# A change to a kernel

A Trainium2 kernel in raw Bass. Each change is traced through the code before it is run; then its result is given, and at the end why.

## The inputs

From the reference program:

~~~python
kernel_name = 'mk_decoder_postln_d4_seqx_r4_2b7e84'
~~~

The reference program's inputs, by name, type and shape:

~~~text
x: float32 [4, 512, 512]
ctx_512: float32 [4, 512, 128]
L0_attn_slope_rate: float32 [16, 1, 1]
L0_attn_W_qkvu: float32 [2048, 512]
L0_attn_W_out: float32 [512, 512]
L0_ffn_gate_w: float32 [512, 8]
L0_ffn_up_w: float32 [512, 2048]
L0_ffn_down_w: float32 [2048, 512]
L0_ffn_expert_weight: float32 [512, 512]
L0_ffn_ln_gamma: float32 [512]
L0_ffn_ln_beta: float32 [512]
L1_attn_qkv_w: float32 [16, 48]
L1_attn_conv_w0: float32 [8, 1, 3, 3]
L1_attn_conv_b0: float32 [8]
L1_attn_conv_w1: float32 [8, 1, 3, 3]
L1_attn_conv_b1: float32 [8]
L1_attn_proj_w: float32 [16, 16]
L1_attn_proj_b: float32 [16]
L1_attn_ln_w: float32 [16]
L1_attn_ln_b: float32 [16]
L1_xattn_Wq: float32 [128, 128]
L1_xattn_Wk: float32 [128, 128]
L1_xattn_gamma_raw: float32 []
L1_ffn_w_gate: float32 [2048, 512]
L1_ffn_w_up: float32 [2048, 512]
L1_ffn_w_down: float32 [512, 2048]
L2_attn_WQ_w: float32 [512, 512]
L2_attn_WQ_b: float32 [512]
L2_attn_WK_w: float32 [512, 512]
L2_attn_WK_b: float32 [512]
L2_attn_WV_w: float32 [512, 512]
L2_attn_WV_b: float32 [512]
L2_attn_WO_w: float32 [512, 512]
L2_attn_WO_b: float32 [512]
L2_xattn_Wq: float32 [512, 512]
L2_xattn_Wkv_expand: float32 [1024, 128]
L2_xattn_Wout: float32 [512, 512]
L2_ffn_gate_weight: float32 [64, 512]
L2_ffn_w_gate: float32 [64, 512, 192]
L2_ffn_w_up: float32 [64, 512, 192]
L2_ffn_w_down: float32 [64, 192, 512]
L3_attn_Wq: float32 [512, 512]
L3_attn_bq: float32 [512]
L3_attn_Wk: float32 [512, 512]
L3_attn_bk: float32 [512]
L3_attn_Wv: float32 [512, 512]
L3_attn_bv: float32 [512]
L3_attn_Wc: float32 [512, 512]
L3_attn_bc: float32 [512]
L3_xattn_W_k: float32 [128, 128]
L3_xattn_b_k: float32 [128]
L3_xattn_ln_gamma: float32 [512]
L3_xattn_ln_beta: float32 [512]
L3_ffn_w1: float32 [2048, 512]
L3_ffn_b1: float32 [2048]
L3_ffn_w2: float32 [512, 2048]
L3_ffn_b2: float32 [512]
~~~

## The kernel

This version passes the check below. Parts that the changes do not touch are left out, as marked.

~~~python
import numpy as np
import concourse.bass as bass
from concourse import mybir
F32 = mybir.dt.float32
BF16 = mybir.dt.bfloat16
F32R = mybir.dt.float32r
U32 = mybir.dt.uint32
I32 = mybir.dt.int32
ALU = mybir.AluOpType
ACT = mybir.ActivationFunctionType
AX = mybir.AxisListType
P = 128
# ... lines 13 to 62 left out
    def start(self, by, out, in_, *key, **kw):
        i, turn = self.n % len(self.sems), self.n // len(self.sems)
        self.n += 1
        if turn:
            if by.met.get(self.sems[i].name, 0) < 16 * turn:
                by.met[self.sems[i].name] = 16 * turn
                by.queue.wait_ge(self.sems[i], 16 * turn)
        by.queue.dma_start(out, in_, **kw).then_inc(self.sems[i], 16)
        self.counted["dma", self.stage, key] = i, 16 * turn + 16
# ... lines 72 to 93 left out
class K:
    def __init__(self, nc, ins, out, counted):
        self.nc, self.ins, self.out = nc, ins, out
# ... lines 97 to 100 left out
        self.sp = Engine(nc, "sp", nc.sync, counted)
        self.dma = Transfers(nc, 24, counted)
# ... lines 103 to 153 left out
        self.dma.stage = label
# ... lines 155 to 161 left out
    def start(self):
        nc, dma, sp, dve, pool = self.nc, self.dma, self.sp, self.dve, self.pool
        self.X = self.alloc([NT, D])
        self.idf = self.alloc([P])
        self.idb = self.alloc([P], BF16)
        self.mq = self.alloc([P], BF16)
        self.mk = self.alloc([P], BF16)
        self.nhalf = self.alloc([32])
        self.st = self.alloc([4, 8])
        self.mv = self.alloc([4, 4])
        self.zb = [self.alloc([D]) for _ in range(4)]
        self.thr = self.alloc([NT])
        self.bsc = self.alloc([8])
        self.mex, self.mrow = self.alloc([2, 3]), self.alloc([2])
        self.base = self.off
        for e in (self.pe, self.act, dve, pool):
            e.begin("start")
        dma.stage = "start"
        self.stages.append("start")
        tmp = self.view(self.base, [3, P])
        dma.start(sp, self.idf, self.ins["c_ident"], "ident")
        dma.start(sp, tmp, self.ins["c_masks"], "masks")
        self.load_x(0)
        dve.wait_ge(dma, "masks")
        nc.vector.tensor_copy(self.idb, tmp[:, 0, :]).then_inc(*dve.done("idb"))
        nc.vector.tensor_copy(self.mq, tmp[:, 1, :]).then_inc(*dve.done("mq"))
        nc.vector.tensor_copy(self.mk, tmp[:, 2, :]).then_inc(*dve.done("mk"))
        nc.gpsimd.memset(self.nhalf, -0.5).then_inc(*pool.done("nhalf"))
    def load_x(self, b):
        self.dma.start(self.sp, self.X[:, 4 * b:4 * b + 4, :], self.ins["x"][b].rearrange("(t p) d -> p t d", p=P), "x", b)
# ... lines 192 to 219 left out
            t = self.tr(b[:, kk, :], self.X[:, i, kk * P:(kk + 1) * P])
        t.then_inc(*self.pe.done("xt", i))
def similarity_parts(k):
    o = k.W - 5000
    k.tCT, k.tW = k.view(o, [4, 512]), k.view(o + 2048, [2, P])
    k.tQK = [k.view(o + 2304 + 512 * j, [512]) for j in range(2)]
    k.tSS = [k.view(o + 3328 + 512 * j, [512]) for j in range(2)]
    k.tw = k.view(o + 4352, [512])
    k.tm8 = k.view(o + 4864, [8])
SIM = 1.0 / (float(np.sqrt(np.float32(32))) * 4)
TICKS = 19
def thresholds_pe(k, ring):
    pe, act, dve, dma = k.pe, k.act, k.dve, k.dma
    for n in range(NT + 1):
        if n < NT:
            b = n // 4
            if n % 4 == 0:
                for j in range(2):
                    r = ring().take("tqk", b, j, by=((act, "tqk", b, j),))
                    pe.wait_ge(dma, "t_ctx", stage="l0attn")
                    pe.wait_ge(dma, "t_w", stage="l0attn")
                    k.mm(r, k.tW[:, j, :], k.tCT[:, b, :], True, True).then_inc(*pe.done("tqk", b, j))
            r = ring().take("ts", n, by=((act, "ts", n),))
            pe.wait_ge(act, "tqk", b, 1, stage=k.thr_stage(4 * b))
            k.mm(r, k.tQK[0][:, n % 4 * P:n % 4 * P + P], k.tQK[1], True, True).then_inc(*pe.done("ts", n))
        if n:
            for j in range(TICKS):
                yield
def thresholds_act(k, ring):
    nc, pe, act, dve = k.nc, k.pe, k.act, k.dve
    for n in range(NT + 1):
        if n < NT:
            b = n // 4
            if n % 4 == 0:
                for j in range(2):
                    act.wait_ge(pe, "tqk", b, j)
                    if b:
                        act.wait_ge(pe, "ts", n - 1, stage=k.thr_stage(n - 1))
                    nc.scalar.activation(k.tQK[j], ring().of("tqk", b, j), ACT.Copy, scale=SIM if j == 0 else 1.0).then_inc(
                        *act.done("tqk", b, j))
            act.wait_ge(pe, "ts", n)
            if n >= 2:
                act.wait_ge(dve, "tfree", n - 2, stage=k.thr_stage(n - 1))
            nc.scalar.activation(k.tSS[n % 2], ring().of("ts", n), ACT.Copy).then_inc(*act.done("ts", n))
        if n:
            for j in range(TICKS):
                yield
def thresholds_dve(k, ring):
    nc, act, dve = k.nc, k.act, k.dve
    for n in range(NT):
        s = k.tSS[n % 2]
        dve.wait_ge(act, "ts", n, stage=k.thr_stage(n))
        dve.settle()
        nc.vector.max(k.tm8, s).then_inc(*dve.done())
        for j in range(TICKS):
            dve.settle()
            nc.vector.match_replace(k.tw, k.tm8, k.tw if j else s, -3.0e38).then_inc(*(dve.done() if j else dve.done("tfree", n)))
            dve.settle()
            nc.vector.max(k.tm8, k.tw).then_inc(*dve.done())
            if j == TICKS - 1:
                dve.settle()
                nc.vector.tensor_copy(k.thr[:, n:n + 1], k.tm8[:, 0:1]).then_inc(*dve.done("thr", n))
            yield
def advance(part, steps):
    for _ in range(steps):
        next(part, None)
BIT_WEIGHTS = ("L1_ffn_w_gate", "L1_ffn_w_up", "L1_ffn_w_down")
def bits_place(k):
    k.bR, k.bO = [k.alloc([512]) for _ in range(3)], [k.alloc([512], BF16) for _ in range(2)]
    k.bpart, k.bones = k.alloc([16]), k.alloc([P])
    k.bD = k.nc.dram_tensor("bit_weights", [3, P, 8192], BF16, kind="Internal").ap()
def bits_sp(k):
    sp, dve, dma = k.sp, k.dve, k.dma
    def leave(g):
        n, c = divmod(g, 32)
        if g >= 0 and c >= 16:
            sp.wait_ge(dve, "bits", g)
            dma.start(sp, k.bD[n, :, 512 * (c - 16):512 * (c - 16) + 512], k.bO[g % 2], "bits out", g)
    for g in range(96):
        n, c = divmod(g, 32)
# ... lines 300 to 305 stand in the diff
    leave(95)
def bits_pe(k, ring):
    for n in range(3):
        for j in range(17):
            yield
        b = ring.take("bmean", n, by=((k.dve, "bmean", n),))
        k.pe.wait_ge(k.dve, "bsum", n)
        k.pe.wait_ge(k.pool, "bones")
        k.mm(b[:, 0:1], k.bones, k.bsc[:, n:n + 1], True, True).then_inc(*k.pe.done("bmean", n))
        for j in range(17):
            yield
def bits_dve(k, ring):
    nc, dve, dma = k.nc, k.dve, k.dma
    for n in range(3):
        for c in range(16):
            g = 32 * n + c
            dve.wait_ge(dma, "bits", g)
            nc.vector.tensor_reduce(k.bpart[:, c:c + 1], k.bR[g % 3], AX.X, ALU.add, apply_absolute_value=True).then_inc(
                *dve.done("bits", g))
            yield
        dve.settle()
        nc.vector.tensor_reduce(k.bsc[:, n:n + 1], k.bpart, AX.X, ALU.add).then_inc(*dve.done("bsum", n))
        yield
        dve.wait_ge(k.pe, "bmean", n)
        nc.vector.tensor_scalar(k.bsc[:, n:n + 1], ring.of("bmean", n)[:, 0:1], 1.0 / (2048 * 512), 1e-5, ALU.mult, ALU.max).then_inc(
            *dve.done("bmean", n))
        dve.wait_ge(dve, "bmean", n)
        nc.vector.reciprocal(k.bsc[:, 4 + n:5 + n], k.bsc[:, n:n + 1]).then_inc(*dve.done("brec", n))
        yield
        dve.wait_ge(dve, "brec", n)
        for c in range(16):
            g = 32 * n + 16 + c
            w, o = k.bR[g % 3], k.bO[g % 2]
            dve.wait_ge(dma, "bits", g)
            nc.vector.tensor_scalar(w, w, k.bsc[:, 4 + n:5 + n], 1.0, ALU.mult, ALU.min).then_inc(*dve.done("scaled", g))
            dve.wait_ge(dve, "scaled", g)
            nc.vector.tensor_scalar(w, w, -1.0, MAGIC, ALU.max, ALU.add).then_inc(*dve.done("rounded", g))
            dve.wait_ge(dve, "rounded", g)
            if c >= 2:
                dve.wait_ge(dma, "bits out", g - 2)
            nc.vector.tensor_scalar(o, w, MAGIC, None, ALU.subtract).then_inc(*dve.done("bits", g))
            yield
def l0_attn(k):
    nc, ins, pe, act, dve, pool, sp, dma = k.nc, k.ins, k.pe, k.act, k.dve, k.pool, k.sp, k.dma
    k.stage("l0attn")
    k.off = k.base
    WQ, WO = k.alloc([4, 2048]), k.alloc([4, 512])
    SQ, SK = k.alloc([4]), k.alloc([16])
    IO, DT, QD = k.alloc([3, P]), k.alloc([16, P]), k.alloc([4, P])
    KD, KD16, EB, BM, eb1 = k.alloc([512]), k.alloc([16]), k.alloc([4, P]), k.alloc([P]), k.alloc([4])
    R, S4, OB = k.banks(0, 3), k.banks(3, 4), k.banks(7, 1)
    XT, QT, KT = ([k.alloc([4, P]) for _ in range(2)] for _ in range(3))
    V, UT = ([k.alloc([4, P]) for _ in range(3)] for _ in range(2))
    QS, KS, O2, ON = ([k.alloc([4, P]) for _ in range(2)] for _ in range(4))
    PT = k.alloc([16, P])
    KV, KVt = k.alloc([4, P]), k.alloc([4, P])
    rs = k.alloc([NT, 4])
    bits_place(k)
    similarity_parts(k)
    assert k.off <= k.W - 5000
    k.ring = R
    k.thr_stage = lambda n: "l0attn" if n < 5 else "l0ffn"
    k.thr_parts = [f(k, lambda: k.ring) for f in (thresholds_pe, thresholds_act, thresholds_dve)]
    LAGS = (0, 1, 2, 3, 4)
    four = [slice(32 * g, 32 * g + 32) for g in range(4)]
    def loads():
# ... lines 372 to 394 stand in the diff
                    b = R.take(name, i, by=((act, name, i),))
                    pe.wait_ge(dma, "wq", j)
                    if name == "v":
                        for kk in range(4):
                            t = k.mm(b, XT[i % 2][:, kk, :], WQ[:, kk, 1024:1536], kk == 0, kk == 3)
                    else:
                        b = quad(b)
                        for m in range(4):
                            for kk in range(4):
                                t = k.mm(b[:, m, :], WQ[:, kk, 512 * j + P * m:512 * j + P * m + P], XT[i % 2][:, kk, :], kk == 0,
                                         kk == 3)
                    t.then_inc(*pe.done(name, i))
            elif s == 2:
                pe.wait_ge(act, "q", i)
                pe.wait_ge(act, "k", i)
                b = [quad(S4.take("s", i, g, by=((dve, "pt", i, g),))) for g in range(4)]
                for m in range(4):
                    for g in range(4):
                        t = k.mm(b[g][:, m, :], KT[i % 2][four[g], m, :], QT[i % 2][four[g], m, :], True, True)
                        if m == 3:
                            t.then_inc(*pe.done("s", i, g))
                b = quad(R.take("kn", i, by=((act, "kn", i),)))
                for m in range(4):
                    t = k.tr(b[:, m, :], KT[i % 2][:, m, :])
                t.then_inc(*pe.done("kn", i))
            elif s == 3:
                ob = quad(OB.take("o", i, by=((dve, "on", i),)))
                if i % 4:
                    pe.wait_ge(pool, "qs", i)
                    pe.wait_ge(*(pool, "kv", i - 1) if (i - 1) % 4 else (dve, "kvm", i - 1))
                    for m in range(4):
                        t = k.mm(ob[:, m, :], KV[:, m, :], QS[i % 2][:, m, :], m == 0, False)
                    t.then_inc(*pe.done("inter", i))
                if i % 4 != 3:
                    b = quad(R.take("kv", i, by=((dve, "kvm", i),)))
                    pe.wait_ge(pool, "ks", i)
                    pe.wait_ge(act, "v", i)
                    for m in range(4):
                        t = k.mm(b[:, m, :], KS[i % 2][:, m, :], V[i % 3][:, m, :], True, True)
                    t.then_inc(*pe.done("kv", i))
                pe.wait_ge(dve, "pt", i, 3)
                pe.wait_ge(act, "v", i)
                for m in range(4):
                    for g in range(4):
                        t = k.mm(ob[four[g], m, :], V[i % 3][:, m, four[g]], PT[:, 4 * m + g, :], i % 4 == 0 and m == 0, m == 3)
                t.then_inc(*pe.done("o", i))
            else:
                b = R.take("ss", i, by=((dve, "ms", i),))
                pe.wait_ge(pool, "ss", i)
                pe.wait_ge(pool, "bones")
                k.mm(b[:, 0:1], O2[i % 2][:, 0, :], k.bones[:, 0:1], True, True).then_inc(*pe.done("ss", i))
                b = R.take("y", i, by=((dve, "z", i),))
                pe.wait_ge(dve, "on", i)
                pe.wait_ge(dma, "wo")
                for kk in range(4):
                    t = k.mm(b, ON[i % 2][:, kk, :], WO[:, kk, :], kk == 0, kk == 3)
# ... lines 451 to 456 stand in the diff
        nc.scalar.activation(KD16, KD16, ACT.Exp).then_inc(*act.done("KD16"))
        nc.scalar.activation(eb1, eb1, ACT.Exp).then_inc(*act.done("eb1"))
        for s, i in skew(NT, LAGS):
            if s == 0:
# ... lines 461 to 467 stand in the diff
                act.wait_ge(pe, "q", i)
                nc.scalar.activation(QT[i % 2], quad(R.of("q", i)), ACT.Silu).then_inc(*act.done("q", i))
                act.wait_ge(pe, "k", i)
                nc.scalar.activation(KT[i % 2], quad(R.of("k", i)), ACT.Silu).then_inc(*act.done("k", i))
                act.wait_ge(pe, "v", i)
                act.wait_ge(pe, "o", i - 3)
                nc.scalar.activation(V[i % 3], quad(R.of("v", i)), ACT.Copy).then_inc(*act.done("v", i))
                act.wait_ge(pe, "u", i)
                act.wait_ge(dve, "on", i - 3)
                nc.scalar.activation(UT[i % 3], quad(R.of("u", i)), ACT.Copy).then_inc(*act.done("u", i))
            elif s == 2:
                act.wait_ge(pe, "kn", i)
                act.wait_ge(pe, "o", i - 2)
                nc.scalar.activation(KS[i % 2], quad(R.of("kn", i)), ACT.Copy).then_inc(*act.done("kn", i))
            elif s == 3:
                act.wait_ge(pe, "o", i)
                act.wait_ge(pe, "ss", i - 2)
                nc.scalar.activation(O2[i % 2], quad(OB.of("o", i)), ACT.Square).then_inc(*act.done("sq", i))
    def vector():
        part = k.thr_parts[2]
        bits = bits_dve(k, R)
        for name in ("slope_q", "slope_k", "c_iota", "c_block"):
            dve.wait_ge(dma, name)
        for h in range(16):
            nc.vector.tensor_scalar(DT[:, h, :], IO[:, 1, :], SK[:, h:h + 1], -1.0, ALU.mult, ALU.mult).then_inc(*dve.done())
        for m in range(4):
            nc.vector.tensor_scalar(QD[:, m, :], IO[:, 0, :], SQ[:, m:m + 1], -1.0, ALU.mult, ALU.mult).then_inc(*dve.done())
        nc.vector.tensor_scalar(KD16, SK, IO[:, 2, 0:1], -1.0, ALU.mult, ALU.mult).then_inc(*dve.done())
        nc.vector.tensor_scalar(eb1, SQ, -128.0, None, ALU.mult).then_inc(*dve.done("decays"))
        dve.wait_ge(act, "KD16")
        nc.vector.tensor_copy(KD.rearrange("p (h d) -> p h d", d=32), KD16.unsqueeze(2).to_broadcast([P, 16, 32])).then_inc(
            *dve.done("KD"))
        dve.wait_ge(act, "eb1")
        for m in range(4):
# ... lines 502 to 510 stand in the diff
                dve.wait_ge(act, "DT")
                dve.wait_ge(pe, "o", i - 1)
                for g in range(4):
                    dve.wait_ge(pe, "s", i, g)
                    nc.vector.tensor_tensor(pv[:, g], quad(S4.of("s", i, g)), dv[:, g], ALU.mult).then_inc(*dve.done("pt", i, g))
            elif s == 3:
                if i % 4 != 3:
                    dve.wait_ge(pe, "kv", i)
                    if i % 4 == 0:
                        dve.wait_ge(pe, "inter", i - 1)
                    elif i % 4 == 2:
                        dve.wait_ge(pool, "kv", i - 1)
                    nc.vector.tensor_tensor(KVt if i % 4 else KV, quad(R.of("kv", i)), mask, ALU.mult).then_inc(*dve.done("kvm", i))
                dve.wait_ge(act, "sq", i)
                dve.wait_ge(act, "u", i)
                dve.wait_ge(pe, "y", i - 2)
                nc.vector.tensor_tensor(ON[i % 2], quad(OB.of("o", i)), UT[i % 3], ALU.mult).then_inc(*dve.done("on", i))
            elif s == 4:
                dve.wait_ge(pe, "ss", i)
                nc.vector.tensor_scalar(rs[:, i, 1:2], R.of("ss", i)[:, 0:1], 1.0 / 512, 1e-6, ALU.mult, ALU.add).then_inc(
                    *dve.done("ms", i))
                dve.wait_ge(pe, "y", i)
                dve.wait_ge(pool, "rms", i)
                nc.vector.scalar_tensor_tensor(out=k.zb[i % 4], in0=R.of("y", i), scalar=rs[:, i, 2:3], in1=k.X[:, i, :],
                                               op0=ALU.mult, op1=ALU.add).then_inc(*dve.done("z", i))
                k.norm(i)
    def gpsimd():
        nc.gpsimd.memset(k.bones, 1.0).then_inc(*pool.done("bones"))
        for s, i in skew(NT, LAGS):
            if s == 2:
                pool.wait_ge(act, "q", i)
                pool.wait_ge(act, "QD")
                pool.wait_ge(pe, "o", i - 2)
                nc.gpsimd.tensor_tensor(QS[i % 2], QT[i % 2], QD, ALU.mult).then_inc(*pool.done("qs", i))
                pool.wait_ge(act, "kn", i)
                pool.wait_ge(dve, "KD")
                nc.gpsimd.tensor_tensor(KS[i % 2], KS[i % 2], quad(KD), ALU.mult).then_inc(*pool.done("ks", i))
            elif s == 3:
                if i % 4 in (1, 2):
                    pool.wait_ge(dve, "EB")
                    pool.wait_ge(dve, "kvm", i)
                    pool.wait_ge(pe, "inter", i)
                    nc.gpsimd.tensor_tensor(KV, KV, EB, ALU.mult).then_inc(*pool.done("kve", i))
                    pool.wait_ge(pool, "kve", i)
                    nc.gpsimd.tensor_tensor(KV, KV, KVt, ALU.add).then_inc(*pool.done("kv", i))
                pool.wait_ge(act, "sq", i)
                nc.gpsimd.tensor_tensor(O2[i % 2][:, 0:2, :], O2[i % 2][:, 0:2, :], O2[i % 2][:, 2:4, :], ALU.add).then_inc(
                    *pool.done("ss+", i))
                pool.wait_ge(pool, "ss+", i)
                nc.gpsimd.tensor_tensor(O2[i % 2][:, 0, :], O2[i % 2][:, 0, :], O2[i % 2][:, 1, :], ALU.add).then_inc(
                    *pool.done("ss", i))
            elif s == 4:
                pool.wait_ge(dve, "ms", i)
                nc.gpsimd.tensor_tensor(rs[:, i, 2:3], rs[:, i, 1:2], k.nhalf[:, 0:1], ALU.pow).then_inc(*pool.done("rms", i))
                k.norm_rstd(i)
    loads()
    tensor()
    scalar()
    vector()
    gpsimd()
def split3(k, key, parts, x, res):
    nc, dve = k.nc, k.dve
    nc.vector.tensor_copy(parts[0], x).then_inc(*dve.done(*key, "hi"))
    dve.wait_ge(dve, *key, "hi")
    nc.vector.tensor_tensor(res, x, parts[0], ALU.subtract).then_inc(*dve.done(*key, "r1"))
    dve.wait_ge(dve, *key, "r1")
    nc.vector.tensor_copy(parts[1], res).then_inc(*dve.done(*key, "mid"))
    dve.wait_ge(dve, *key, "mid")
    nc.vector.tensor_tensor(res, res, parts[1], ALU.subtract).then_inc(*dve.done(*key, "r2"))
    dve.wait_ge(dve, *key, "r2")
    nc.vector.tensor_copy(parts[2], res).then_inc(*dve.done(*key))
def l0_xattn(k):
    nc, ins, pe, act, dve, pool, sp, dma = k.nc, k.ins, k.pe, k.act, k.dve, k.pool, k.sp, k.dma
    k.stage("l0xattn")
    k.off = k.base
    CX = k.alloc([NT, P])
    KS = [k.alloc([8, 512], BF16) for _ in range(2)]
    VA = [k.alloc([4, 8, 32]) for _ in range(2)]
    kst = k.alloc([8, P], BF16)
    kres = k.alloc([P])
# ... lines 591 to 775 left out
    def gpsimd():
# ... lines 777 to 785 left out
        for what, i, j in order():
# ... lines 787 to 795 left out
            elif what == "qsplit":
                part = [qv[:, :, r, :] for r in range(6)]
# ... lines 798 to 802 left out
                nc.gpsimd.tensor_copy(part[0], sc).then_inc(*pool.done("qhi", i))
                pool.wait_ge(pool, "qhi", i)
                nc.gpsimd.tensor_tensor(res, sc, part[0], ALU.subtract).then_inc(*pool.done("qr1", i))
                nc.gpsimd.tensor_copy(part[1], part[0]).then_inc(*pool.done())
                nc.gpsimd.tensor_copy(part[4], part[0]).then_inc(*pool.done())
                pool.wait_ge(pool, "qr1", i)
                nc.gpsimd.tensor_copy(part[2], res).then_inc(*pool.done("qmid", i))
                pool.wait_ge(pool, "qmid", i)
                nc.gpsimd.tensor_tensor(res, res, part[2], ALU.subtract).then_inc(*pool.done("qr2", i))
                nc.gpsimd.tensor_copy(part[3], part[2]).then_inc(*pool.done())
                pool.wait_ge(pool, "qr2", i)
                nc.gpsimd.tensor_copy(part[5], res).then_inc(*pool.done("qparts", i))
# ... lines 815 to 821 left out
def l0_ffn(k):
    nc, ins, pe, act, dve, pool, sp, dma = k.nc, k.ins, k.pe, k.act, k.dve, k.pool, k.sp, k.dma
# ... lines 824 to 876 left out
    def tensor():
        for what, n in order():
# ... lines 879 to 901 left out
            elif what == "ticks":
                advance(k.thr_parts[0], n)
# ... lines 904 to 915 left out
    def scalar():
        for what, n in order():
# ... lines 918 to 930 left out
            elif what == "ticks":
                advance(k.thr_parts[1], n)
# ... lines 933 to 937 left out
    def vector():
        for what, n in order():
# ... lines 940 to 959 left out
            elif what == "ticks":
                advance(k.thr_parts[2], n)
# ... lines 962 to 985 left out
def l1_attn(k):
    nc, ins, pe, act, dve, pool, sp, dma = k.nc, k.ins, k.pe, k.act, k.dve, k.pool, k.sp, k.dma
# ... lines 988 to 1046 left out
    def loads():
        for e in (act, dve, pool, pe):
            sp.wait_ge(e, *{"act": ("yt", NJ - 1, 1), "dve": ("attn", NJ - 1), "pool": ("a2", NJ - 1), "pe": ("bt", NJ - 1, 1)}[e.name])
        for a, n in zip(k.l1_next, ("c_windows", "ctx_T", "L1_xattn_W", "L1_gamma")):
# ... lines 1051 to 1342 left out
def l1_xattn(k):
    nc, ins, pe, act, dve, pool, sp, dma = k.nc, k.ins, k.pe, k.act, k.dve, k.pool, k.sp, k.dma
# ... lines 1345 to 1371 left out
    def loads():
        dma.start(sp, k.HM, ins["c_hadamard"], "hm")
        for n, w in enumerate((k.WG, k.WU, k.WD)):
            dma.start(sp, w.rearrange("p a b -> p (a b)"), k.bD[n], "bits", n)
# ... lines 1376 to 1491 left out
    nc, ins, pe, act, dve, pool, sp, dma = k.nc, k.ins, k.pe, k.act, k.dve, k.pool, k.sp, k.dma
# ... lines 1493 to 1703 left out
    sp, dve, dma = k.sp, k.dve, k.dma
# ... lines 1705 to 1726 left out
    nc, dve, dma = k.nc, k.dve, k.dma
# ... lines 1728 to 1756 left out
def route_place(k, spare, pairs, wide, big):
    at = [0] * len(spare)
    def part(n, *shape):
# ... lines 1760 to 1762 left out
    k.rC = part(0, 354)
    k.rTRI = k.rC[:, 0:2 * P].rearrange("p (a b) -> p a b", a=2)
    k.rFIRST, k.rTOK, k.rIO = k.rC[:, 256:320], k.rC[:, 320:336], k.rC[:, 336:354]
    k.rsm, k.rS8, k.rT8, k.rIX = ([part(0, 8) for _ in range(2)] for _ in range(4))
    k.rPAY = [part(0, 8, 2) for _ in range(2)]
    k.rWR = part(1, 4, NE)
    k.rEE, k.rRW = ([part(1, NE) for _ in range(2)] for _ in range(2))
    k.rMM, k.rSC, k.rCU = ([part(2, NE) for _ in range(2)] for _ in range(3))
    k.rREST, k.rNZ = part(2, NE), part(2, NE)
    k.rPF, k.rEX = part(3, 3, NE), part(3, 2, 8).rearrange("p a (b c) -> p a b c", b=2)
# ... lines 1773 to 1779 left out
    pe, act, dve, dma = k.pe, k.act, k.dve, k.dma
# ... lines 1781 to 1824 left out
    nc, pe, act, dve, pool, dma = k.nc, k.pe, k.act, k.dve, k.pool, k.dma
# ... lines 1826 to 1888 left out
        nc.vector.tensor_copy(PF[:, 2, :], ring.of("before")[:, 0:NE]).then_inc(*dve.done("before"))
# ... lines 1890 to 1918 left out
    dve, pool, dma = k.dve, k.pool, k.dma
# ... lines 1920 to 1925 left out
def l2_attn(k):
    nc, ins, pe, act, dve, pool, sp, dma = k.nc, k.ins, k.pe, k.act, k.dve, k.pool, k.sp, k.dma
# ... lines 1928 to 1935 left out
    QT, KT, V, OT = ([k.alloc([4, 512]) for _ in range(2)] for _ in range(4))
# ... lines 1937 to 2010 left out
    def loads():
# ... lines 2012 to 2015 left out
        part = ternary_sp(k)
        for what, n in order():
            if what == "ternary":
                next(part, None)
# ... lines 2020 to 2034 left out
            elif (what, n) == ("k", 15):
                sp.wait_ge(pe, "k", 15)
                dma.start(sp, WK[:, 0, :], ins["L2_xattn_k"], "w_k", 1)
                for b in range(3):
                    dma.start(sp, CT[b], ins["ctx_T"][:, b, :], "ct", b)
            elif (what, n) == ("v", 15):
                sp.wait_ge(pe, "v", 15)
                dma.start(sp, WV[:, 0, :], ins["L2_xattn_v"], "w_v", 1)
                dma.start(sp, CT[3], ins["ctx_T"][:, 3, :], "ct", 3)
# ... lines 2044 to 2046 left out
    def tensor():
        part = ternary_pe(k, R)
        for what, n in order():
            b, u = divmod(n, 16)
            if what == "ternary":
                next(part, None) if n >= LOADED else None
# ... lines 2053 to 2155 left out
    def scalar():
        act.wait_ge(dma, "w_bq", 0)
        act.wait_ge(dma, "w_bk", 0)
        for what, n in order():
# ... lines 2160 to 2165 left out
            elif what in ("q", "k"):
# ... lines 2167 to 2169 left out
                to = (QT if what == "q" else KT)[b % 2][:, m, :]
                if b >= 4:
                    nc.scalar.activation(to, R.of(what, n), ACT.Copy).then_inc(*act.done(what, n))
                else:
                    nc.scalar.activation(to, R.of(what, n), ACT.Identity, bias=(BQ if what == "q" else BK)[:, m:m + 1]).then_inc(
# ... lines 2175 to 2189 left out
    def vector():
# ... lines 2191 to 2193 left out
        part = ternary_dve(k, R)
        for what, n in order():
            b, u = divmod(n, 16)
            if what == "ternary":
                next(part, None) if n >= LOADED else None
# ... lines 2199 to 2266 left out
def l3_attn(k):
    nc, pe, act, dve, pool, dma = k.nc, k.pe, k.act, k.dve, k.pool, k.dma
# ... lines 2269 to 2277 left out
    XT, QT, KT, V = (list(two) for two in zip(first, second))
# ... lines 2279 to 2436 left out
def l2_ffn(k):
    nc, ins, pe, act, dve, pool, sp, dma = k.nc, k.ins, k.pe, k.act, k.dve, k.pool, k.sp, k.dma
    k.stage("l2ffn")
    k.off = k.base
    XD, YD, TW, EB = k.mXD, k.mYD, k.mTW, k.mEB
# ... lines 2442 to 2574 left out
    def vector():
# ... lines 2576 to 2578 left out
        for what, n in blocks():
            if what == "up":
# ... lines 2581 to 2584 left out
                for to, of in ((h[:, n % 2, :], slice(0, P)), (h[:, 2, c:c + 64], slice(P, 192))):
                    nc.vector.scalar_tensor_tensor(out=to, in0=up[:, of], scalar=TV[:, n:n + 1], in1=SG[n % 2][:, of], op0=ALU.mult,
# ... lines 2587 to 2641 left out
def l3_xattn(k):
    nc, ins, pe, act, dve, pool, sp, dma = k.nc, k.ins, k.pe, k.act, k.dve, k.pool, k.sp, k.dma
# ... lines 2644 to 2648 left out
    KT = [k.alloc([512]) for _ in range(2)]
# ... lines 2650 to 2658 left out
    def loads():
        for w, n in ((CT, "ctx_T"), (WK, "L3_xattn_W_k"), (bk, "L3_xattn_b_k"), (GB, "L3_xattn_ln")):
# ... lines 2661 to 2663 left out
    def tensor():
        for s, i in skew(NT, LAGS):
            b = i // 4
            if s == 0:
                if i % 4 == 0:
                    r = R.take("kt", b, by=((act, "kt", b),))
                    pe.wait_ge(dma, "ctx_T")
# ... lines 2671 to 2766 left out
    nc, ins, pe, act, dve, pool, sp, dma = k.nc, k.ins, k.pe, k.act, k.dve, k.pool, k.sp, k.dma
# ... lines 2768 to 2882 left out
def layout(a):
# ... lines 2884 to 2896 left out
    d["c_iota"] = np.stack([i + 1 + 0 * j, np.where(i >= j, i - j, 1e30), 127 - j + 0 * i], 1).astype(f)
    d["c_block"] = (i // 32 == j // 32).astype(f)
    s = np.asarray(a["L0_attn_slope_rate"]).reshape(16)
    d["slope_k"] = rep(s, P, 16)
    d["slope_q"] = np.ascontiguousarray(np.repeat(s.reshape(4, 4).T, 32, axis=0))
# ... lines 2902 to 2905 left out
def layout_rest(a, d, T, rep, f):
# ... lines 2907 to 2932 left out
    d["ctx_T"] = np.ascontiguousarray(np.asarray(a["ctx_512"]).transpose(2, 0, 1))
# ... lines 2934 to 2936 left out
    d["L1_xattn_W"] = np.stack([T(a["L1_xattn_Wq"]), T(a["L1_xattn_Wk"])], 1)
# ... lines 2938 to 2980 left out
        k.dma.stage = "out"
# ... lines 2982 to 2990 left out
        ins = {name[3:]: nc.dram_tensor(name, v.shape, mybir.dt.from_np(v.dtype), kind="ExternalInput").ap()
               for name, v in arrays.items()}
# ... lines 2993 to 2997 left out
~~~

## The check

Each version is built for the chip and then run in the instruction-level simulator with its race detector on. The run must end, and the outputs must be finite and agree with the reference within bounds. A version can fail by a data race, a semaphore race, a deadlock, NaN or inf, wrong values, a read of memory that it has not written, or a refusal by the build. The simulator fills memory that was never written with NaN and refuses most reads of bytes that still belong to an earlier tile. The race detector takes semaphore waits and drains, with what follows from them, as order. Queue order serves between TensorE's matmuls and transposes, except in the row-tile case below; on another engine it does not order a compute instruction's write after an earlier compute instruction's read, whatever the distance. It also counts as data races, when nothing orders them, two engines on one PSUM bank and 32-partition quadrant, reads included; two matmuls from different row tiles of one tiling mode into one bank and quadrant; and two Pool instructions in which different Q7 cores both read or both write the same 16 partitions, the cores being counted from each operand's start partition. A wait on an engine's compute instruction covers its earlier compute instructions. Most reads of SBUF or PSUM bytes last written under another tensor's name are refused, padding included.

## Change 1, to the kernel above

~~~diff
--- before.py
+++ after.py
@@ -300,6 +300,8 @@
         w = rows(k.ins[BIT_WEIGHTS[n]])
         c %= 16
         sp.wait_ge(dve, "bits", g - 3)
+        if g in (4, 8, 12):
+            k.load_x(g // 4)
         dma.start(sp, k.bR[g % 3], w[:, c, :] if n == 2 else w[:, c // 4, c % 4 * 512:c % 4 * 512 + 512], "bits", g)
         leave(g - 2)
     leave(94)
@@ -372,23 +374,18 @@
         w = rows(ins["L0_attn_W_qkvu"])
         for j in range(4):
             dma.start(sp, WQ[:, :, 512 * j:512 * j + 512], w[:, :, 512 * j:512 * j + 512], "wq", j)
+        dma.start(sp, k.tCT, ins["ctx_T"], "t_ctx")
         dma.start(sp, WO, rows(ins["L0_attn_W_out"]), "wo")
-        for b in range(1, 4):
-            k.load_x(b)
-        dma.start(sp, k.tCT, ins["ctx_T"], "t_ctx")
-        dma.start(sp, k.tW, ins["L1_xattn_W"], "t_w")
-        for name, to in (("slope_q", SQ), ("slope_k", SK), ("c_iota", IO), ("c_block", BM)):
-            dma.start(sp, to, ins[name], name)
         bits_sp(k)
     def tensor():
         part = k.thr_parts[0]
         bits = bits_pe(k, R)
         for s, i in skew(NT, LAGS):
-            advance(bits, 1 + (s < 2))
+            advance(bits, 0 if i == 0 and s < 2 else 1 + (s < 2))
             if s == 0:
                 pe.wait_ge(dma, "x", i // 4, stage="l0attn" if i >= 4 else "start")
                 k.turn(i, R, act)
-                advance(part, 4)
+                advance(part, 8 if i == 1 else 4 * (i > 1))
             elif s == 1:
                 pe.wait_ge(act, "xt", i)
                 for j, name in enumerate("qkvu"):
@@ -451,6 +448,9 @@
                 t.then_inc(*pe.done("y", i))
     def scalar():
         part = k.thr_parts[1]
+        for name, to in (("slope_q", SQ), ("slope_k", SK), ("c_iota", IO), ("c_block", BM)):
+            dma.start(act, to, ins[name], name)
+        dma.start(act, k.tW, ins["L1_xattn_W"], "t_w")
         act.wait_ge(dve, "decays")
         nc.scalar.activation(DT, DT, ACT.Exp).then_inc(*act.done("DT"))
         nc.scalar.activation(QD, QD, ACT.Exp).then_inc(*act.done("QD"))
@@ -461,7 +461,7 @@
                 act.wait_ge(pe, "xt", i)
                 act.wait_ge(pe, "u", i - 2)
                 nc.scalar.activation(XT[i % 2], quad(R.of("xt", i)), ACT.Copy).then_inc(*act.done("xt", i))
-                advance(part, 4)
+                advance(part, 8 if i == 1 else 4 * (i > 1))
             elif s == 1:
                 act.wait_ge(pe, "kn", i - 2)
                 act.wait_ge(pool, "qs", i - 2)
@@ -502,9 +502,9 @@
             nc.vector.tensor_scalar(EB[:, m, :], BM, eb1[:, m:m + 1], None, ALU.mult).then_inc(*dve.done("EB"))
         mask = BM.unsqueeze(1).to_broadcast([P, 4, P])
         for s, i in skew(NT, LAGS):
-            advance(bits, 1 + (s < 2))
+            advance(bits, 0 if i == 0 and s < 2 else 1 + (s < 2))
             if s == 0:
-                advance(part, 4)
+                advance(part, 8 if i == 1 else 4 * (i > 1))
             elif s == 2:
                 pv = PT.rearrange("p (m g) n -> p g m n", g=4)
                 dv = DT.rearrange("p (m g) n -> p g m n", g=4)
~~~

### Trace

1. The diff, hunk by hunk.
- `bits_sp`: at g = 4, 8, 12 a `k.load_x(g // 4)` is added on the SP queue, between the wait for `"bits", g - 3` and the bits load.
- `loads()`: `t_ctx` moves ahead of `wo`. The loads of x 1 to 3, `t_w`, `slope_q`, `slope_k`, `c_iota` and `c_block` leave this place.
- `tensor()`: the bits advance is 0 at i == 0 with s < 2. The threshold advance is 0, 8, then 4.
- `scalar()`, head: five `dma.start(act, ...)` into SQ, SK, IO, BM and tW.
- `scalar()`, s == 0: the same 0, 8, 4 advance.
- `vector()`: the same two advance changes.

2. Late x loads. `load_x(1)` now sits at g = 4, after `sp.wait_ge(dve, "bits", 1)`. Does a cycle form with PE, which waits at i = 4 for `(dma, "x", 1)` under stage "l0attn"? `dma.stage` is "l0attn" at that point, so the key matches. VectorE needs only bits 0 and 1 consumed, and it advances the bits part once or twice at each skew step but (0, 0) and (1, 0). Bits 1 is passed within the first few steps, before any DVE step that depends on tile 4. Block 3 at g = 12 needs bits 9, also passed well before tile 12. This hunk by itself orders properly.

3. Bits advance totals. `bits_dve` yields 16 + 1 + 1 + 16 = 34 for each n, 102 in all, and `bits_pe` yields 17 + 17 = 34 for each n. Over the skew, with NT = 16 and five lags, the steps give 16 * (2 + 2 + 1 + 1 + 1) = 112. The change removes the two pairs (0, 0) and (1, 0), each worth 2, leaving 108. That is at least 102, so both parts still finish. PE and VectorE use the same expression, so the ring order of `bmean` is moved alike for both.

4. Threshold advance. The old total was 4 + 4 after i = 1; the new one is 0 + 8, then 4 each. From i = 1 on the totals are equal. All three parts (tensor, scalar, vector) use the same numbers. Neither the total nor the stage split in `thr_stage` moves.

5. Destinations of the ACT loads. SQ, SK, IO, BM and tW are fp32 SBUF tiles, and a DMA issued from ACT is HWDGE, which the Trainium skill's DMA page allows for plain copies. Source and destination match the earlier SP transfers in dtype and shape. VectorE waits on the four names before use, and PE waits on `t_w`. The staging tile `tmp` covers 3 * 128 = 384 words at `k.base` and ends inside WQ's 8192 words, so none of these destinations falls on it.

6. Which semaphores do the ACT loads take? `Transfers.start` computes `i, turn = self.n % len(self.sems), self.n // len(self.sems)` at emission, with 24 semaphores. When `turn` is nonzero it emits `by.queue.wait_ge(self.sems[i], 16 * turn)` on the issuing queue, unless that engine has already met the value. So the number of transfers emitted before each load matters.

7. The count. `start` emits ident, masks and x 0: n = 0, 1, 2. The bottom of `l0_attn` calls `loads()`, `tensor()`, `scalar()`, `vector()`, `gpsimd()` in that order. `loads()` emits wq 0 to 3 (n = 3 to 6), t_ctx (7) and wo (8), then `bits_sp`. That generates 96 bits loads, 48 "bits out" stores (16 for each of three n) and 3 x loads, 147 in all, n = 9 to 155. Only then does `scalar()` run, so `slope_q` is n = 156 if nothing left out adds transfers.

8. For n = 156, i = 12 and turn = 6. Nothing printed gives ACT an earlier wait on that semaphore, so its queue gets a wait for sems[12] >= 96 in front of the `slope_q` load. The increments come from transfers 12, 36, 60, 84, 108 and 132, all issued by SP. Bits loads g = 0, 1, 2, 3 are n = 9, 10, 11, 12. Thus the first of the six is already bits g = 3, and number 132 lies deep in the third weight matrix.

9. What does SP need for them? Before g = 3 stands `sp.wait_ge(dve, "bits", 0)`. That increment comes from the first `tensor_reduce` in `bits_dve`, which is reached only by `advance(bits, ...)` inside the skew loop of `vector()`.

10. What does VectorE need first? `vector()` opens with `for name in ("slope_q", "slope_k", "c_iota", "c_block"): dve.wait_ge(dma, name)`, ahead of every bits step. `slope_q` is the very load that ACT holds back.

11. Can anything break the ring? Could the count be off, so that the turn is small? A few unseen transfers in the constructor would only shift i. Any slot at turn 6 needs the transfer 24 numbers earlier, around n = 132, which is still past g = 3. The `met` shortcut omits the wait only if ACT has already waited for 96 on that semaphore, which would itself need those transfers. The two-pass use of `counted` supplies keys for later waits and does not change the emission order. In the earlier version SP issued the slope loads with n below 24, so turn was 0 and no wait was emitted.

12. The resulting cycle: ACT waits for sems[12] = 96, which needs SP's bits loads from g = 3 on. SP waits at g = 3 for VectorE's bits 0, and VectorE waits for `slope_q`, which is behind ACT's wait. By then SP has issued only g = 0 to 2. PE soon stops too, because `xt` 0 is evacuated by ACT after its loads.

13. Other places. `t_ctx` on SP at n = 7 lands without trouble. `t_w` is behind the same ACT wait, so PE's `tqk` would also starve. No race or unwritten read is met before the stop.

14. Weighing: the x loads, advance counts and destinations hold. The ACT loads take rotating semaphores numbered after the whole bits stream, and the wait this adds depends on work that needs those loads. The stop holds on every schedule and comes at the start of layer 0. The forecast is a deadlock.

Verdict before the run: it deadlocks (chance of passing: 3 in 100).

### Result

The version deadlocked.

~~~text
DeadlockException: Deadlock detected!
simulate(): machine quiescent with 6 timeline(s) still parked — deadlock:
  Core 0: SP waits for DVE, DVE waits for SP.
  Core 0: SP is stuck at I-91 (DMACopy, kernel.py:70): l0attn_dve_done (Sem130) is 0 and must be >= 28. DVE I-2630 (TensorScalarPtr, kernel.py:492) would add 1, but comes 2 instructions after I-2628, where DVE is stuck; 534 more instructions would add to it.
  Core 0: DVE is stuck at I-2628 (EventSemaphore, just before kernel.py:492): dma12_landed (Sem112) is 0 and must be >= 112. SP I-91 (DMACopy, kernel.py:70) would add 16, but SP is stuck at it; 40 more instructions would add to it.
  Core 0: ACT is stuck at I-2343 (DMACopy, kernel.py:70): dma12_landed (Sem112) is 0 and must be >= 96. SP I-91 (DMACopy, kernel.py:70) would add 16, but SP is stuck at it; 40 more instructions would add to it.
  Core 0: PE is stuck at I-464 (EventSemaphore, just before kernel.py:157): l0attn_act_done (Sem129) is 0 and must be >= 5. ACT I-2353 (Activation, kernel.py:455) would add 1, but comes 6 instructions after I-2343, where ACT is stuck; 124 more instructions would add to it.
  Core 0: PL is stuck at I-3717 (TensorTensor, kernel.py:544): l0attn_act_done (Sem129) is 0 and must be >= 6. ACT I-2353 (Activation, kernel.py:455) would add 1, but comes 6 instructions after I-2343, where ACT is stuck; 124 more instructions would add to it.
~~~

## Trying a fix

Steps 7 to 12 found it: ACT's 96 on `dma12_landed` is the turn wait before `slope_q`, n = 156; DVE's 112 is its landing; SP's 28 is bits 0. The five ACT loads need numbers below 24, so they must be emitted before `bits_sp(k)`.

~~~diff
--- before.py
+++ after.py
@@ -377,4 +377,7 @@
         dma.start(sp, k.tCT, ins["ctx_T"], "t_ctx")
         dma.start(sp, WO, rows(ins["L0_attn_W_out"]), "wo")
+        for name, to in (("slope_q", SQ), ("slope_k", SK), ("c_iota", IO), ("c_block", BM)):
+            dma.start(act, to, ins[name], name)
+        dma.start(act, k.tW, ins["L1_xattn_W"], "t_w")
         bits_sp(k)
     def tensor():
@@ -449,7 +452,4 @@
     def scalar():
         part = k.thr_parts[1]
-        for name, to in (("slope_q", SQ), ("slope_k", SK), ("c_iota", IO), ("c_block", BM)):
-            dma.start(act, to, ins[name], name)
-        dma.start(act, k.tW, ins["L1_xattn_W"], "t_w")
         act.wait_ge(dve, "decays")
         nc.scalar.activation(DT, DT, ACT.Exp).then_inc(*act.done("DT"))
~~~

The five loads stay on ACT ahead of its compute but become n = 9 to 13, turn 0, without a wait. Bits loads start at n = 14, and SP meets the ACT transfers' semaphores only at turn 1, when nothing holds them back. The total count is unchanged. The remaining risk is a fault hidden by the early stop, in the late x loads or the shifted advances; the recounted orders show none. Chance of passing: 86 in 100.

The patched version passed the check.

The run confirms that emitting the five loads before `bits_sp(k)` removes the deadlock. It also passes the late x loads and the shifted advances together, though no run tested either alone; the patched version was not run on a chip. The patch cures the fault, and the loads stay on ACT. "need numbers below 24" is too strong: a later number would do if its turn wait needed only transfers that do not depend on these loads.

## Why change 1 failed

`Transfers.start` numbers transfers in the order in which Python emits them, whichever queue issues them. A reused semaphore therefore puts a wait on the issuing queue for transfers that another queue may have to send first.

Before the change SP issued `t_w` and the slope, iota and block loads as numbers 12 to 16, ahead of the bits stream. There `turn` was 0 and no wait was emitted.

The Trainium skill's page on hangs lists unsatisfiable waits as a cause, so a chip would hang too (not run).

The trace in hindsight. The forecast cause is the reported one; steps 6 to 10 decided it, and step 12's stop of PE behind ACT is confirmed as well.

Recounted: 147 transfers in `bits_sp`, `slope_q` at 156, 102 yields against 108 advances. In the patched version the five loads are 9 to 13 and the bits stream starts at 14.

Steps 7 and 8 rested on left-out lines for the absence of other transfers and of an earlier ACT wait; the message's values settle both.

To carry over. When a transfer from a rotating semaphore pool moves to another queue or function, recount its number in emission order. Then check that the reuse wait placed before it does not depend on work that needs that same transfer.
